# A change to a kernel

A Trainium2 kernel in raw Bass. Each change is traced through the code before it is run; then its result is given, and at the end why.

## The inputs

The reference program's inputs, by name, type and shape:

~~~text
L0_attn_x: float32 [2, 2048, 512]
L0_attn_wq_w: float32 [512, 512]
L0_attn_wq_b: float32 [512]
L0_attn_wk_w: float32 [512, 512]
L0_attn_wk_b: float32 [512]
L0_attn_wkl_w: float32 [512, 128]
L0_attn_wkl_b: float32 [128]
L0_attn_wv_w: float32 [512, 512]
L0_attn_wv_b: float32 [512]
L0_attn_wvl_w: float32 [512, 128]
L0_attn_wvl_b: float32 [128]
L0_attn_upk_w: float32 [16, 128, 32]
L0_attn_upk_b: float32 [16, 32]
L0_attn_upv_w: float32 [16, 128, 32]
L0_attn_upv_b: float32 [16, 32]
L0_attn_wo_w: float32 [512, 512]
L0_attn_wo_b: float32 [512]
L0_ffn_gate_w: float32 [8, 512]
L0_ffn_w_gate: float32 [8, 512, 352]
L0_ffn_w_up: float32 [8, 512, 352]
L0_ffn_w_down: float32 [8, 352, 512]
L0_ffn_sw_gate: float32 [512, 352]
L0_ffn_sw_up: float32 [512, 352]
L0_ffn_sw_down: float32 [352, 512]
~~~

## The kernel

This version passes the check below. Parts that the changes do not touch are left out, as marked.

~~~python
from contextlib import ExitStack
import concourse.bass as bass
from concourse import mybir
F32 = mybir.dt.float32
F32R = mybir.dt.float32r
I32 = mybir.dt.int32
U32 = mybir.dt.uint32
ALU = mybir.AluOpType
ACT = mybir.ActivationFunctionType
AX = mybir.AxisListType
P = 128
BATCH, SEQ, D = 2, 2048, 512
T = BATCH * SEQ
H, DH, DL = 16, 32, 128
KD = D // P
CH = 512
NCH = T // CH
CPB = SEQ // CH
TPC = CH // P
# ... lines 20 to 22 left out
FS = [(0, P), (P, P), (2 * P, F - 2 * P)]
NF = len(FS)
NT = T // P
class Alloc:
    def __init__(self, nc, ctx):
        self.nc, self.ctx = nc, ctx
    def sb(self, name, shape, dt=F32):
        return self.ctx.enter_context(self.nc.sbuf_tensor(name, shape, dt))
    def bank(self, name, cols=512, dt=F32):
        return self.ctx.enter_context(self.nc.psum_tensor(name, [P, cols], dt))
# ... lines 33 to 50 left out
def phase_project(nc, x, w, scratch):
    with ExitStack() as ctx:
        al = Alloc(nc, ctx)
# ... lines 54 to 75 left out
        tb = [al.bank(f"a_tb{n}") for n in range(KD)]
        ob = [al.bank(f"a_ob{n}") for n in range(4)]
# ... lines 78 to 99 left out
        s_st = al.sem("a_stored")
# ... lines 101 to 103 left out
        with nc.Block() as block:
            @block.sync
            def _(sp):
# ... lines 107 to 120 left out
                def store(c):
                    rows = "(k p) t -> p k t"
                    sp.wait_ge(s_out, c * NP + K0)
                    sp.dma_start(scratch["qh"][c].rearrange(rows, p=P), f32(qh[:])).then_inc(s_st, 16)
                    sp.dma_start(scratch["ql"][c].rearrange(rows, p=P), f32(ql[:])).then_inc(s_st, 16)
                    sp.wait_ge(s_out, c * NP + V0)
                    sp.dma_start(scratch["kh"][c].rearrange(rows, p=P), f32(kh[:])).then_inc(s_st, 16)
                    sp.dma_start(scratch["kl"][c].rearrange(rows, p=P), f32(kl[:])).then_inc(s_st, 16)
                    sp.wait_ge(s_out, c * NP + NP)
                    sp.dma_start(scratch["v"][c].rearrange("(t p) n -> p t n", p=P), vo[:]).then_inc(s_st, 16)
                    sp.wait_ge(s_st, c * 80 + 80)
# ... lines 132 to 134 left out
            @block.gpsimd
            def _(g):
                make_identity(g, ident, s_id, 0)
                g.memset(mhalf[:], -0.5).then_inc(s_vare, 1)
                def chunk(c, first=False):
# ... lines 140 to 143 left out
                    g.tensor_scalar(vare[:], mv[:, :, 1], EPS, None, ALU.add).then_inc(s_vare, 1)
# ... lines 145 to 149 left out
            @block.scalar
# ... lines 151 to 187 left out
            @block.vector
            def _(v):
# ... lines 190 to 208 left out
                def low(c, js):
                    for j in js:
                        if j < V0:
# ... lines 212 to 216 left out
                            ins = v.scalar_tensor_tensor(out=dst, in0=ob[j % 4][:], scalar=bias, in1=f32(hi), op0=ALU.add, op1=ALU.subtract)
                        else:
                            v.wait_ge(s_mm, c * NP + j + 1)
                            ins = v.tensor_tensor(vo[:, j - V0], ob[j % 4][:], vb[:], ALU.add)
# ... lines 221 to 226 left out
                v.tensor_tensor(bcol[:, 4, 2:4], ob[2][:, 0:2], bcol[:, 4, 0:2], ALU.add).then_inc(s_split, 1)
# ... lines 228 to 239 left out
            @block.tensor
            def _(pe):
# ... lines 242 to 271 left out
                def products(c, js, first=False):
                    for j in js:
                        if not (first and j < 4):
                            pe.wait_ge(s_out, c * NP + (j - 3 if j >= 4 else -((NP - 1 - j) % 4)))
                        bank = ob[j % 4][:]
                        if j < K0:
                            if j == 0:
                                pe.wait_ge(s_xl, c * KD + KD)
                            for k in range(KD):
                                wh, wl = ((fh[:, j, k], fl[:, j, k]) if j < Q0 else
                                          (wqh[:, k, (j - Q0) * P:(j - Q0 + 1) * P], wql[:, k, (j - Q0) * P:(j - Q0 + 1) * P]))
                                ins = mm3(nc, bank, wh, wl, xh[:, k], xl[:, k], k == 0, k == KD - 1)
                        elif j < V0:
                            m = j - K0
                            ins = mm3(nc, bank, uh[:, 0, m * P:(m + 1) * P], ul[:, 0, m * P:(m + 1) * P], lh[:, 0], ll[:, 0], True, True)
                        else:
                            t = j - V0
                            ins = mm3(nc, bank, lh[:, 1, t * P:(t + 1) * P], ll[:, 1, t * P:(t + 1) * P], uh[:, 1], ul[:, 1], True, True)
# ... lines 290 to 302 left out
HG = 4
PAIRS = 2
NQ = SEQ // CH
SCALE = 1.0 / DH ** 0.5
POOL_TILES = ((), (0, 1, 2, 4, 5), (0, 1, 2, 4, 5, 7, 8), (0, 1, 2, 4, 5, 7, 8, 10, 11, 12))
FINISH = (2, 4, 4, 2)
KRING = 6
def attention_steps():
    units = [(it, q) for it in range(NG) for q in range(NQ)]
    steps, first_step = [], []
    for u, (it, q) in enumerate(units):
# ... lines 314 to 317 left out
def key_chunk_before(it, j):
    before = NQ * it + j - KRING
    return divmod(before, NQ) if before >= 0 else None
def attention_plan(units, steps, first_step):
    stream, pending, turn_at = [], None, {}
    for u, (it, q) in enumerate(units):
# ... lines 324 to 328 left out
            stream.append(("turn", pending))
        stream += items[lag:]
        pending = u
    turn_at[pending] = len(stream)
    stream.append(("turn", pending))
    def cost(item):
        if item[0] == "turn":
            return 500
        _, u, t, h, c = item
        return 150 + min(CH, (TPC * units[u][1] + t + 1) * P - c * CH)
    def room(n):
        u, q, kt, p = steps[n]
        width = CH - max(kt - TPC * q, 0) * P
        work = 2 * max(width, 2 * P) + 100 * (kt >= TPC * q)
        if p:
            work += 4 * width
        elif kt not in POOL_TILES[q]:
            work += 4 * width
        return work
    costs = [cost(i) for i in stream]
    total = [0]
    for x in costs:
        total.append(total[-1] + x)
    rooms = [0]
    for n in range(len(steps)):
        rooms.append(rooms[-1] + room(n))
    released = []
    for u, (it, q) in enumerate(units):
        at = 0
        if it:
            at = first_step[u - NQ + 1] + 5
            kb = key_chunk_before(it, q)
            if kb is not None:
                at = max(at, first_step[NQ * kb[0] + NQ - 1] + 2 * TPC * (kb[1] + 1) + 5)
        released.append(at)
    due = [max(first_step[u] - 6, 0) for u in range(len(units))]
    start = turn_at[0] + 1
    upto, pos = [], start
    for n in range(len(steps)):
        slope = 0.0
        for u in range(len(units)):
            if turn_at[u] >= pos:
                slope = max(slope, (total[turn_at[u] + 1] - total[pos]) / max(rooms[due[u]] - rooms[n], 1400))
        upto_cost = slope * (rooms[n + 1] - rooms[n]) + (total[pos] if n == 0 else carry)
        while pos < len(stream) and total[pos] + costs[pos] / 2 < upto_cost:
            if stream[pos][0] == "max" and released[stream[pos][1]] > n:
                upto_cost = total[pos]
                break
            pos += 1
        carry = upto_cost
        upto.append(pos)
    turn_step = {}
    for n in range(len(steps)):
        for i in range(upto[n - 1] if n else start, upto[n]):
            if stream[i][0] == "turn":
                turn_step[stream[i][1]] = n
    for u in range(1, len(units)):
        assert turn_step[u] < first_step[u], (u, turn_step[u], first_step[u])
    return stream, start, upto, turn_at, turn_step
class Ahead:
    def __init__(self, al):
        self.wos, self.wob = al.sb("wo", [P, KD, D]), al.sb("wo_b", [P, D])
        self.gw = al.sb("gate_w", [P, KD, E])
        self.raw = (al.sb("sw_gu", [P, 2, KD, F]), al.sb("sw_d", [P, NF, D]))
        self.oin = al.sb("oin", [P, KD, CH])
        self.rin = al.sb("rin", [P, KD, CH])
def load_attention(dma, scratch, c, ahead):
    return dma(ahead.oin[:], scratch["oT"][bass.ds(c, 1)].rearrange("c (k p) t -> p (c k) t", p=P))
def load_rows(dma, x, c, xin):
    return dma(xin[:], x[bass.ds(c * CH, CH), :].rearrange("(t p) n -> p t n", p=P))
def load_reciprocals(dma, scratch, c, ahead):
    loads = []
    for j in range(H // KD):
        src = scratch["rsum"][bass.ds(c, 1), bass.ds(j, 1), :]
        src = bass.AP(src.tensor, src.offset, [[0, DH], [H // KD * CH, KD], [1, CH]])
        loads.append(dma(ahead.rin[j * DH:(j + 1) * DH], src))
    return loads
def batch_rows(scratch, name, b):
    return scratch[name][b * CPB:(b + 1) * CPB].rearrange("c h t -> (c h) t")
def phase_attention(nc, x, w, scratch, ahead):
# ... lines 409 to 415 stand in the diff
    for what in stream:
        maxes_before.append(maxes_before[-1] + (what[0] == "max"))
    pool_ops, one_ops = [], []
    for n, (u, q, kt, p) in enumerate(steps):
        if kt in POOL_TILES[q]:
            if kt != POOL_TILES[q][0]:
                pool_ops.append(n)
        elif p:
            one_ops.append(n)
    summed = [u for u, (it, q) in enumerate(units) if POOL_TILES[q]]
    def masked(n):
        u, q, kt, p = steps[n]
        return TPC * PAIRS * u + PAIRS * (kt - TPC * q) + p
    def item_shares(n):
        here, there = upto[n - 1] if n else start, upto[n]
        return [here + (there - here) * k // 3 for k in range(4)]
    def pool_count(n):
        u, q, kt, p = steps[n]
        if kt == POOL_TILES[q][0]:
            n += PAIRS * (POOL_TILES[q][1] - POOL_TILES[q][0])
        return pool_ops.index(n) + 1
    def pool_total(u):
        return sum(n < first_step[u + 1] for n in pool_ops)
    def ones_count(n):
        return one_ops.index(n + 1 - steps[n][3]) + 1
    def ones_total(u):
        return sum(n < first_step[u + 1] for n in one_ops)
    def key_slot(it, j):
        return (NQ * it + j) % KRING
    def unit_ending(n, offset):
        for u in range(NU):
            if first_step[u + 1] + (offset[units[u][1]] if isinstance(offset, tuple) else offset) == n:
                return u
        return None
    with ExitStack() as ctx:
        al = Alloc(nc, ctx)
        ident = al.sb("b_ident", [P, P])
        ones = al.sb("b_ones", [P, DH])
        qb = al.sb("b_q", [MROW + 1, HG, SEQ], F32R)
        kb = al.sb("b_k", [MROW + 1, HG, KRING * CH], F32R)
        vbuf = al.sb("b_v", [P, SEQ // P, HG * DH])
        pt = [al.sb(f"b_pt{n}", [P, 2, CH]) for n in range(NPB)]
        acc = [al.sb(f"b_acc{n}", [P, HG, CH]) for n in range(2)]
        mpart = [al.sb(f"b_mpart{n}", [P, TPC, HG, NQ]) for n in range(2)]
        mt = [al.sb(f"b_mt{n}", [P, TPC, MROW + 1]) for n in range(2)]
        rows = [al.sb(f"b_rows{n}", [MROW + 1, CH], F32R) for n in range(2)]
        ost = [al.sb(f"b_ost{n}", [P, CH]) for n in range(2)]
# ... lines 463 to 470 stand in the diff
        s_cst = al.sem("b_constants_made")
        s_set = al.sem("b_buffers_set")
        s_ahead = al.sem("b_weights_in")
        s_sum = al.sem("b_sums_in")
        s_rec = al.sem("b_reciprocals_made")
        s_rst = al.sem("b_reciprocals_stored")
        s_first = al.sem("b_chunk_in")
        s_q = [al.sem(f"b_q{j}_in") for j in range(NQ)]
        s_k = [[al.sem(f"b_k{j}_in{n}") for n in range(2)] for j in range(NQ)]
        s_v = [al.sem(f"b_v{j}_in") for j in range(NQ)]
        s_item = al.sem("b_item_made")
        s_red = al.sem("b_partial_max")
        s_mcol = al.sem("b_max_columns")
        s_turn = al.sem("b_max_rows")
        s_row = [al.sem(f"b_row{j}_in") for j in range(NQ)]
        s_st = al.sem("b_scores_made")
        s_msk = al.sem("b_scores_masked")
        s_exp = al.sem("b_exp_made")
        s_pv = al.sem("b_values_used")
        s_one = al.sem("b_ones_used")
        s_add = al.sem("b_pool_added")
        s_fin = al.sem("b_sums_finished")
        s_oev = al.sem("b_out_read")
        s_sev = al.sem("b_sums_read")
        s_ost = [al.sem(f"b_out_stored{n}") for n in range(2)]
        s_sst = [al.sem(f"b_sums_stored{n}") for n in range(2)]
        NCST = 7
        NSET = 3
        with nc.Block() as block:
            @block.gpsimd
            def _(g):
                make_identity(g, ident, s_cst, 0)
                g.memset(sooner[:], 0.0).then_inc(s_cst, 1)
                g.wait_ge(s_cst, 3)
                g.affine_select(out=sooner[:], in_=sooner[:], compare_op=ALU.is_ge, fill=-1e30, base=0,
                                pattern=[[1, P]], channel_multiplier=-1).then_inc(s_cst, 1)
                g.memset(ones[:], 1.0).then_inc(s_cst, 1)
                g.memset(later[:], 0.0).then_inc(s_cst, 1)
                g.wait_ge(s_cst, 6)
                g.affine_select(out=later[:, CH - P:], in_=later[:, CH - P:], compare_op=ALU.is_ge, fill=-1e30, base=0,
                                pattern=[[-1, P]], channel_multiplier=1).then_inc(s_cst, 1)
                for i, n in enumerate(pool_ops):
                    u, q, kt, p = steps[n]
                    f = summed.index(u)
                    out = acc[f % 2][:, 2 * p:2 * p + 2]
                    lo = max(kt - TPC * q, 0) * P
                    so_far = out
                    if kt == POOL_TILES[q][1]:
                        so_far = pt[(n - PAIRS * (kt - POOL_TILES[q][0])) % NPB][:]
                        if f >= 2:
# ... lines 521 to 527 stand in the diff
            @block.sync
            def _(sp):
                def load_q(it, j):
                    b, g = divmod(it, GPB)
                    for n, name in enumerate(("qh", "ql", "qh")):
                        src = scratch[name][b * CPB + j, g * P:(g + 1) * P, :].rearrange("(h d) t -> d h t", h=HG)
                        sp.dma_start(f32(qb[n * DH:(n + 1) * DH, :, j * CH:(j + 1) * CH]), src).then_inc(s_q[j], 16)
                def load_k(it, j):
                    b, g = divmod(it, GPB)
                    at = key_slot(it, j) * CH
                    for n, name in enumerate(("kh", "kh", "kl")):
                        src = scratch[name][b * CPB + j, g * P:(g + 1) * P, :].rearrange("(h d) t -> d h t", h=HG)
                        sp.dma_start(f32(kb[n * DH:(n + 1) * DH, :, at:at + CH]), src).then_inc(s_k[j][it % 2], 16)
                def load_v(it, j):
                    b, g = divmod(it, GPB)
                    src = scratch["v"][b * CPB + j, :, g * P:(g + 1) * P].rearrange("(t k) d -> k t d", k=P)
                    sp.dma_start(vbuf[:, TPC * j:TPC * (j + 1), :], src).then_inc(s_v[j], 16)
                def turn_rows(u):
                    it, q = units[u]
                    sp.wait_ge(s_turn, u + 1)
                    src = f32(rows[u % 2][0:MROW + 1:DH, :])
                    sp.dma_start(f32(qb[MROW:MROW + 1, :, q * CH:(q + 1) * CH]), src).then_inc(s_row[q], 16)
                def store_out(u):
                    it, q = units[u]
                    b, g = divmod(it, GPB)
                    sp.wait_ge(s_oev, u + 1)
                    sp.dma_start(scratch["oT"][b * CPB + q, g * P:(g + 1) * P, :], ost[u % 2][:]).then_inc(s_ost[u % 2], 16)
                def store_sums(u):
                    it, q = units[u]
                    b, g = divmod(it, GPB)
                    sp.wait_ge(s_sev, u + 1)
                    sp.dma_start(scratch["sums"][b * CPB + q, g * HG:(g + 1) * HG, :], sst[u % 2][0:MROW + 1:DH, :]).then_inc(s_sst[u % 2], 16)
                def load_weights():
                    sp.dma_start(ahead.wos[:], w["wo_w"].rearrange("(k p) n -> p k n", p=P)).then_inc(s_ahead, 16)
                    sp.dma_start(ahead.wob[:], broadcast_rows(w["wo_b"], D)).then_inc(s_ahead, 16)
                    with nc.allow_non_contiguous_dma(reason="router weights as columns"):
                        for k in range(KD):
                            sp.dma_start(ahead.gw[:, k], w["gate_w"][:, k * P:(k + 1) * P].rearrange("e p -> p e")).then_inc(s_ahead, 16)
                    load_ffn(sp.dma_start, FfnRaw(ahead.raw), w["sw_gate"], w["sw_up"], w["sw_down"], s_ahead)
                for j in range(NQ):
                    load_q(0, j)
                    load_k(0, j)
                    if j == 0:
                        load_v(0, 0)
                for j in range(1, NQ):
                    load_v(0, j)
                load_k(1, 0)
                load_k(1, 1)
                turn_rows(0)
                for n in range(NS):
                    u, q, kt, p = steps[n]
                    it = units[u][0]
# ... lines 580 to 586 stand in the diff
                            load_k(*divmod(later, NQ))
# ... lines 588 to 594 stand in the diff
                            turn_rows(s)
                    at = n - 4
                    if at >= 0:
                        vu, vq, vkt, vp = steps[at]
                        if vq == NQ - 1 and vkt % TPC == TPC - 1 and vp and units[vu][0] + 1 < NG:
                            sp.wait_ge(s_pv, (at + 1) // 2)
                            load_v(units[vu][0] + 1, vkt // TPC)
                    done = unit_ending(n, 3)
                    if done is not None:
                        store_out(done)
                    done = unit_ending(n, tuple(f + 2 for f in FINISH))
                    if done is not None:
                        store_sums(done)
                    if n == first_step[NQ * (NG - 3)]:
                        load_weights()
                    if n == first_step[NQ * (NG - 1)]:
                        for k in range(2):
                            sp.wait_ge(s_ost[k], 16 * CPB * GPB // 2)
                            sp.wait_ge(s_sst[k], 16 * CPB * GPB // 2)
                        sp.dma_start(sums[:], batch_rows(scratch, "sums", 0)).then_inc(s_sum, 16)
                        load_attention(sp.dma_start, scratch, 0, ahead).then_inc(s_first, 16)
                    if n == first_step[NQ * NG - 1]:
                        sp.wait_ge(s_rec, 1)
                        sp.dma_start(batch_rows(scratch, "rsum", 0), rsum[:]).then_inc(s_rst, 16)
                        sp.wait_ge(s_rst, 16)
                        for ins in load_reciprocals(sp.dma_start, scratch, 0, ahead):
                            ins.then_inc(s_first, 16)
                store_out(NU - 1)
                store_sums(NU - 1)
                sp.wait_ge(s_first, 16 * (1 + H // KD))
                sp.wait_ge(s_ahead, 16 * (2 + KD + 4))
                for k in range(2):
                    sp.wait_ge(s_ost[k], 16 * NU // 2)
                    sp.wait_ge(s_sst[k], 16 * NU // 2)
            @block.vector
            def _(v):
                def partial_max(i):
                    _, u, t, h, c = stream[i]
                    q = units[u][1]
                    w = min(CH, (TPC * q + t + 1) * P - c * CH)
# ... lines 635 to 641 stand in the diff
                    if (t, h, c) == (TPC - 1, HG - 1, q):
                        v.wait_ge(s_red, maxes_before[i + 1])
                        v.tensor_reduce(mt[u % 2][:, :, 0:MROW + 1:DH], mpart[u % 2][:, :, :, 0:q + 1],
                                        AX.X, ALU.max, negate=True).then_inc(s_mcol, 1)
                v.memset(f32(kb[MROW:MROW + 1]), 1.0).then_inc(s_set, 1)
                for n in range(2):
                    v.memset(mt[n][:], 0.0).then_inc(s_set, 1)
                v.wait_ge(s_set, NSET)
                v.wait_ge(s_cst, NCST)
                for i in range(start):
                    if stream[i][0] == "max":
                        partial_max(i)
# ... lines 654 to 662 stand in the diff
                        if stream[i][0] == "max":
                            partial_max(i)
                    if steps[n][2] >= TPC * steps[n][1]:
                        mask(n)
                    for i in range(some, there):
                        if stream[i][0] == "max":
                            partial_max(i)
                    if n == first_step[NQ * NG - 2]:
                        v.wait_ge(s_sum, 16)
                        v.reciprocal(rsum[:], sums[:]).then_inc(s_rec, 1)
            @block.scalar
            def _(act):
# ... lines 675 to 684 stand in the diff
                        if steps[before][2] in POOL_TILES[steps[before][1]]:
# ... lines 686 to 693 stand in the diff
                        act.wait_ge(s_row[units[u - 2][1]], 16 * (units[u - 2][0] + 1))
                    act.activation(rows[u % 2][:], mxb[turn_at[u] % NMX][0:MROW + 1, :], ACT.Copy).then_inc(s_turn, 1)
                def read_out(u):
                    act.wait_ge(s_pv, first_step[u + 1] // 2)
                    if u >= 2:
                        act.wait_ge(s_ost[u % 2], 16 * (u // 2))
                    act.activation(ost[u % 2][:], ob[:], ACT.Copy).then_inc(s_oev, 1)
                def read_sums(u):
                    if u in summed:
                        act.wait_ge(s_fin, summed.index(u) + 1)
                    else:
                        act.wait_ge(s_one, ones_total(u))
                    if u >= 2:
                        act.wait_ge(s_sst[u % 2], 16 * (u // 2))
                    act.activation(sst[u % 2][:], sb[:], ACT.Copy).then_inc(s_sev, 1)
                copy_rows(0)
                for n in range(NS):
                    for u in range(NU):
                        if turn_step.get(u) == n:
                            copy_rows(u)
                    exps(n)
                    done = unit_ending(n, 1)
                    if done is not None:
                        read_out(done)
                    done = unit_ending(n, FINISH)
                    if done is not None:
                        read_sums(done)
                read_out(NU - 1)
                read_sums(NU - 1)
            @block.tensor
            def _(pe):
                def item(i):
                    what = stream[i]
                    bank = mxb[i % NMX]
                    if i >= NMX:
                        if stream[i - NMX][0] == "max":
                            pe.wait_ge(s_red, maxes_before[i - NMX + 1])
                        else:
                            pe.wait_ge(s_turn, stream[i - NMX][1] + 1)
                    if what[0] == "max":
                        _, u, t, h, c = what
                        it, q = units[u]
                        w = min(CH, (TPC * q + t + 1) * P - c * CH)
                        if (t, h, c) == (0, 0, 0):
                            pe.wait_ge(s_q[q], 48 * (it + 1))
                        if (t, h) == (0, 0) and c == q:
                            pe.wait_ge(s_k[c][it % 2], 48 * (it // 2 + 1))
                        at = key_slot(it, c) * CH
                        ins = pe.matmul(bank[:, 0:max(w, 2 * P)], qb[0:KR, h, q * CH + t * P:q * CH + (t + 1) * P],
                                        kb[0:KR, h, at:at + max(w, 2 * P)], start=True, stop=True)
                        ins.then_inc(s_item, 1)
                    else:
                        u = what[1]
                        pe.wait_ge(s_mcol, u + 1)
                        for t in range(TPC):
                            ins = pe.transpose(bank[0:MROW + 1, t * P:(t + 1) * P], mt[u % 2][:, t, :], ident[:])
                        ins.then_inc(s_item, 1)
                def score(n, j):
                    u, q, kt, p = steps[n]
# ... lines 753 to 774 stand in the diff
                        pe.wait_ge(s_v[q], 16 * (it + 1))
                    for h in range(HG):
                        ins = pe.matmul(ob[h * DH:(h + 1) * DH, lo:], vbuf[:, kt, h * DH:(h + 1) * DH],
                                        pt[(2 * m + h // 2) % NPB][:, h % 2, lo:],
                                        start=(kt == 0), stop=(kt == TPC * q + TPC - 1))
                    ins.then_inc(s_pv, 1)
                def count_ones(m):
                    u, q, kt, _ = steps[2 * m]
                    if kt in POOL_TILES[q]:
                        return
                    lo = max(kt - TPC * q, 0) * P
                    begin = min(k for k in range(TPC * (q + 1)) if k not in POOL_TILES[q])
                    if kt == begin and u:
                        pe.wait_ge(s_sev, u)
                    for h in range(HG):
                        ins = pe.matmul(sb[h * DH:(h + 1) * DH, lo:], ones[:],
                                        pt[(2 * m + h // 2) % NPB][:, h % 2, lo:],
                                        start=(kt == begin), stop=(kt == TPC * q + TPC - 1 and not POOL_TILES[q]))
                    ins.then_inc(s_one, 1)
                def finish(u):
                    pe.wait_ge(s_add, pool_total(u))
                    for h in range(HG):
                        ins = pe.matmul(sb[h * DH:(h + 1) * DH, :], ones[:], acc[summed.index(u) % 2][:, h],
                                        start=False, stop=True)
                    ins.then_inc(s_fin, 1)
                pe.wait_ge(s_cst, NCST)
                pe.wait_ge(s_set, NSET)
                for i in range(start):
                    item(i)
                for n in range(NS):
                    here, *some = item_shares(n)
                    score(n, 0)
                    for i in range(here, some[0]):
                        item(i)
                    if n % 2 == 0 and n >= 4:
                        count_ones((n - 4) // 2)
                    if n % 2 and n >= 3:
                        values((n - 3) // 2)
                    for i in range(some[0], some[1]):
                        item(i)
                    score(n, 1)
                    for i in range(some[1], some[2]):
                        item(i)
                    done = unit_ending(n, FINISH)
                    if done is not None and done in summed:
                        finish(done)
                values(NS // 2 - 1)
                count_ones(NS // 2 - 2)
                count_ones(NS // 2 - 1)
                finish(NU - 1)
class FfnRaw:
    def __init__(self, raw):
        self.gu, self.d = raw
class FfnWeights:
    def __init__(self, al, name, raw=None):
        if raw is None:
            raw = (al.sb(f"{name}_gu", [P, 2, KD, F]), al.sb(f"{name}_d", [P, NF, D]))
        self.gu, self.d = raw
        self.guh, self.gul = al.sb(f"{name}_guh", [P, 2, KD, F], F32R), al.sb(f"{name}_gul", [P, 2, KD, F], F32R)
        self.dh, self.dl = al.sb(f"{name}_dh", [P, NF, D], F32R), al.sb(f"{name}_dl", [P, NF, D], F32R)
    def down_parts(self):
        w = FS[-1][1]
        return [(self.d[:, 0:NF - 1], self.dh[:, 0:NF - 1], self.dl[:, 0:NF - 1]),
                (self.d[0:w, NF - 1], self.dh[0:w, NF - 1], self.dl[0:w, NF - 1])]
def load_ffn(dma, wt, gate, up, down, sem):
    dma(wt.gu[:, 0], gate.rearrange("(k p) f -> p k f", p=P)).then_inc(sem, 16)
    dma(wt.gu[:, 1], up.rearrange("(k p) f -> p k f", p=P)).then_inc(sem, 16)
    dma(wt.d[:, 0:NF - 1], down[0:(NF - 1) * P].rearrange("(k p) n -> p k n", p=P)).then_inc(sem, 16)
    dma(wt.d[0:FS[-1][1], NF - 1], down[(NF - 1) * P:F]).then_inc(sem, 16)
def gate_up(nc, bank, wt, which, f, xh, xl):
    lo, w = FS[f]
    for k in range(KD):
        ins = mm3(nc, bank[0:w, :], wt.guh[:, which, k, lo:lo + w], wt.gul[:, which, k, lo:lo + w],
                  xh[:, k], xl[:, k], k == 0, k == KD - 1)
    return ins
def down(nc, bank, wt, hh, hl, t, slices=range(NF)):
    for f in slices:
        w = FS[f][1]
        ins = mm3(nc, bank, hh[0:w, f, t * P:(t + 1) * P], hl[0:w, f, t * P:(t + 1) * P],
                  wt.dh[0:w, f], wt.dl[0:w, f], f == 0, f == NF - 1)
    return ins
def phase_shared(nc, x, scratch, ahead):
    with ExitStack() as ctx:
        al = Alloc(nc, ctx)
# ... lines 859 to 882 left out
        ab = [al.bank(f"c_ab{n}") for n in range(2)]
        lb = al.bank("c_lb")
        fb = [al.bank(f"c_fb{n}") for n in range(5)]
# ... lines 886 to 921 left out
        with nc.Block() as block:
            @block.sync
# ... lines 924 to 960 left out
            @block.gpsimd
            def _(g):
                make_identity(g, ident, s_cst, 0)
                g.memset(mhalf[:], -0.5).then_inc(s_cst, 1)
                def before_norm(c, first=False):
# ... lines 966 to 970 left out
                    for t in range(TPC):
                        ins = g.tensor_tensor(xw[:, t], xin[:, t], wob[:], ALU.add)
                    ins.then_inc(s_xw, 1)
                    wait_apart(g, s_var, c * TPC + TPC, s_gpass)
                    g.tensor_scalar(vare[:], mv[:, :, 1], EPS, None, ALU.add).then_inc(s_vare, 1)
# ... lines 976 to 981 left out
            @block.scalar
            def _(act):
# ... lines 984 to 1011 left out
                for raw, hi, lo in wt.down_parts():
# ... lines 1013 to 1027 left out
            @block.vector
            def _(v):
# ... lines 1030 to 1032 left out
                def residual(c, first=False):
# ... lines 1034 to 1036 left out
                    for t in range(TPC):
                        v.wait_ge(s_at, c * TPC + t + 1)
                        v.tensor_tensor(x1[:, t], ab[t % 2][:], xw[:, t], ALU.add).then_inc(s_x1, 1)
# ... lines 1040 to 1072 left out
                def add_shared(c, ts, first=False):
# ... lines 1074 to 1076 left out
                    for t in ts:
                        v.wait_ge(s_dn, c * TPC + t + 1)
                        v.tensor_tensor(acc[:, t], fb[(2 * NF + t) % 5][:], x1k[:, t], ALU.add).then_inc(s_acc, 1)
# ... lines 1080 to 1085 left out
                for raw, hi, lo in wt.down_parts():
                    v.tensor_tensor(lo, raw, f32(hi), ALU.subtract).then_inc(s_wl, 1)
# ... lines 1088 to 1111 left out
            @block.tensor
# ... lines 1113 to 1190 left out
def phase_route(nc, keep, w, scratch):
    with ExitStack() as ctx:
        al = Alloc(nc, ctx)
# ... lines 1194 to 1197 left out
        before = al.sb("d_before", [P, P])
# ... lines 1199 to 1220 left out
        pre, tob = al.bank("d_pre"), al.bank("d_totals")
        idb = al.bank("d_idb")
# ... lines 1223 to 1232 left out
        with nc.Block() as block:
            @block.vector
            def _(v):
# ... lines 1236 to 1242 left out
                def over(ap, n, axis):
                    return ap.unsqueeze(axis).to_broadcast([P, n, E] if axis == 1 else [P, ap.shape[1], n])
# ... lines 1245 to 1247 left out
                for n in range(2):
# ... lines 1249 to 1253 left out
                    if n == 0:
                        step(v.scalar_tensor_tensor(out=both[:], in0=oh[0][:], scalar=-3e38, in1=lg[:], op0=ALU.mult, op1=ALU.add))
                        src = both
                step(v.tensor_tensor(both[:], oh[0][:], oh[1][:], ALU.add), "both")
# ... lines 1258 to 1260 left out
                for e in range(E):
                    step(v.tensor_tensor_scan(cum[:, :, e], ones[:, 0:NT], tot[:, :, e], 0.0, ALU.mult, ALU.add))
                step(v.tensor_tensor(cmp1[:], steps[:], over(cum[:, NT - 1, :], T // SLOTS, 2), ALU.is_lt))
                step(v.tensor_reduce(nb[:], cmp1[:], AX.X, ALU.add))
                step(v.tensor_tensor_scan(endb[:], ones[:, 0:E], nb[:], 0.0, ALU.mult, ALU.add))
# ... lines 1266 to 1268 left out
                step(v.tensor_reduce(ebf[:], cmp2[:], AX.X, ALU.add))
# ... lines 1270 to 1272 left out
                step(v.tensor_tensor(cum[:], cum[:], over(startb[:], NT, 1), ALU.add))
                step(v.tensor_tensor(cum[:], pre[:, 0:NT * E].rearrange("p (t e) -> p t e", t=NT), cum[:], ALU.add))
                for n in range(2):
                    step(v.tensor_tensor(a[:], cum[:], oh[n][:], ALU.mult))
                    step(v.tensor_reduce(slotf[n][:], a[:], AX.X, ALU.add))
# ... lines 1278 to 1282 left out
                for n in range(2):
                    wide = [P, NT, NC]
                    step(v.tensor_tensor(at_col[n][:], column[:].unsqueeze(1).to_broadcast(wide),
                                         high[n][:].unsqueeze(2).to_broadcast(wide), ALU.is_equal), f"column{n}")
                    if n:
                        step(v.tensor_tensor(at_col[n][:], at_col[n][:], tok[:].unsqueeze(2).to_broadcast(wide), ALU.mult))
                    step(v.tensor_tensor(at_lane[n][:], lane[:].unsqueeze(1).to_broadcast([P, NT, P]),
                                         low[n][:].unsqueeze(2).to_broadcast([P, NT, P]), ALU.is_equal), f"placed{n}")
                v.wait_ge(s_ex, 1)
                step(v.tensor_scalar(den[:], ex[:], 1.0, None, ALU.add))
# ... lines 1293 to 1296 left out
            @block.sync
# ... lines 1298 to 1303 left out
            @block.gpsimd
            def _(g):
# ... lines 1306 to 1320 left out
                g.tensor_tensor(at_col[0][:], at_col[0][:], tok[:].unsqueeze(2).to_broadcast([P, NT, NC]), ALU.mult).then_inc(s_first, 1)
            @block.scalar
            def _(act):
                act.wait_ge(s_v, marks["gap"])
                act.activation(ex[:], ex[:], ACT.Exp).then_inc(s_ex, 1)
            @block.tensor
# ... lines 1327 to 1345 left out
def phase_experts(nc, keep, w, scratch):
    with ExitStack() as ctx:
        al = Alloc(nc, ctx)
# ... lines 1349 to 1357 left out
        tbk = [al.bank(f"e_tb{n}") for n in range(2)]
        fb = [al.bank(f"e_fb{n}") for n in range(2 * NF)]
# ... lines 1360 to 1383 left out
        with nc.Block() as block:
            @block.sync
# ... lines 1386 to 1402 left out
            @block.gpsimd
# ... lines 1404 to 1414 left out
            @block.scalar
            def _(act):
                def split(b, n, some, first=False):
# ... lines 1418 to 1421 left out
                    for raw, hi, lo in parts(n)[some]:
# ... lines 1423 to 1447 left out
            @block.vector
            def _(v):
                def split(b, n, some):
                    for j, (raw, hi, lo) in list(enumerate(parts(n)))[some]:
                        v.wait_ge(s_wh, b * WP + j + 1)
                        v.tensor_tensor(lo, raw, f32(hi), ALU.subtract).then_inc(s_wl, 1)
# ... lines 1454 to 1478 left out
            @block.tensor
# ... lines 1480 to 1508 left out
def phase_combine(nc, keep, scratch, out):
    RING = 4
    with ExitStack() as ctx:
        al = Alloc(nc, ctx)
# ... lines 1513 to 1520 left out
        with nc.Block() as block:
            @block.gpsimd
# ... lines 1523 to 1530 left out
            @block.sync
# ... lines 1532 to 1537 left out
            @block.scalar
# ... lines 1539 to 1544 left out
            @block.vector
            def _(v):
                for t in range(NT):
# ... lines 1548 to 1552 left out
                    v.scalar_tensor_tensor(out=mid[:], in0=y[0][n][:], scalar=keep["weight"][0][:, t:t + 1], in1=acc[n][:],
                                           op0=ALU.mult, op1=ALU.add).then_inc(s_m, 1)
# ... lines 1555 to 1557 left out
                    v.scalar_tensor_tensor(out=res[n][:], in0=y[1][n][:], scalar=keep["weight"][1][:, t:t + 1], in1=mid[:],
                                           op0=ALU.mult, op1=ALU.add).then_inc(s_r, 1)
# ... lines 1560 to 1566 left out
    def dram(name, shape, dt=F32):
        return nc.dram_tensor(name, shape, dt, kind="Internal").ap()
# ... lines 1569 to 1583 left out
        al = Alloc(nc, ctx)
# ... lines 1585 to 1601 left out
    arrays, ins = {}, {}
# ... lines 1603 to 1605 left out
        ins[name] = nc.dram_tensor(f"in_{name}_dram", a.shape, _mybir.dt.from_np(a.dtype), kind="ExternalInput").ap()
    shape, dtype = _OUTS[0]
# ... lines 1608 to 1611 left out
~~~

## The check

Each version is built for the chip and then run in the instruction-level simulator with its race detector on. The run must end, and the outputs must be finite and agree with the reference within bounds. A version can fail by a data race, a semaphore race, a deadlock, NaN or inf, wrong values, a read of memory that it has not written, or a refusal by the build. The simulator fills memory that was never written with NaN and refuses most reads of bytes that still belong to an earlier tile.

## Change 1, to the kernel above

~~~diff
--- before.py
+++ after.py
@@ -409,7 +409,7 @@
     units, steps, first_step = attention_steps()
     stream, start, upto, turn_at, turn_step = attention_plan(units, steps, first_step)
     NS, NU = len(steps), len(units)
-    NPB, NST, NMX = 8, 2, 2
+    NPB, NST, NMX = 8, 3, 3
     KR = HG * DH - DH
     MROW = KR
     maxes_before = [0]
@@ -463,8 +463,8 @@
         sst = [al.sb(f"b_sst{n}", [P, CH]) for n in range(2)]
         sooner = al.sb("b_sooner", [P, P])
         later = al.sb("b_later", [P, CH])
-        unread = [al.sb(f"b_unread{n}", [P, CH], mybir.dt.bfloat16) for n in range(2)]
-        stb = [al.bank(f"b_st{n}", 2 * CH) for n in range(NST)]
+        unread = [al.sb(f"b_unread{n}", [P, CH], mybir.dt.bfloat16) for n in range(NMX)]
+        stb = al.bank("b_st", NST * CH)[:].rearrange("k (n q) -> k n q", n=NST)
         mxb = [al.bank(f"b_mx{n}") for n in range(NMX)]
         ob, sb = al.bank("b_ob"), al.bank("b_sb")
         sums, rsum = al.sb("b_sums", [CPB * H, CH]), al.sb("b_rsum", [CPB * H, CH])
@@ -521,7 +521,7 @@
                             g.wait_ge(s_fin, f - 1)
                     else:
                         g.wait_ge(s_add, i - 1)
-                    g.wait_ge(s_exp, n + 1)
+                    g.wait_ge(s_exp, 2 * n + 2)
                     if kt == POOL_TILES[q][1]:
                         assert lo == 0
                     g.tensor_tensor(out[:, :, lo:], so_far[:, :, lo:], pt[n % NPB][:, :, lo:], ALU.add).then_inc(s_add, 1)
@@ -580,7 +580,7 @@
                     if n and kt == 0 and p == 0:
                         jt, j = units[u - 1]
                         if jt + 1 < NG:
-                            sp.wait_ge(s_st, n)
+                            sp.wait_ge(s_st, 2 * n)
                             load_q(jt + 1, j)
                         later = NQ * jt + j + KRING
                         if j == NQ - 1 and later < NG * NQ:
@@ -588,7 +588,7 @@
                     if q == NQ - 1 and kt % TPC == 0 and p == 0 and kt:
                         later = NQ * it + kt // TPC - 1 + KRING
                         if later < NG * NQ:
-                            sp.wait_ge(s_st, n)
+                            sp.wait_ge(s_st, 2 * n)
                             load_k(*divmod(later, NQ))
                     for s in range(NU):
                         if turn_step.get(s) == n:
@@ -635,7 +635,7 @@
                     v.wait_ge(s_item, i + 1)
                     part = mpart[u % 2][:, t, h, c:c + 1]
                     if c == q:
-                        v.tensor_tensor_reduce(unread[i % 2][:, 0:w], mxb[i % NMX][:, 0:w], later[:, CH - w:], 1.0, -3e38,
+                        v.tensor_tensor_reduce(unread[i % NMX][:, 0:w], mxb[i % NMX][:, 0:w], later[:, CH - w:], 1.0, -3e38,
                                                ALU.add, ALU.max, part).then_inc(s_red, 1)
                     else:
                         v.tensor_reduce(part, mxb[i % NMX][:, 0:w], AX.X, ALU.max).then_inc(s_red, 1)
@@ -654,9 +654,16 @@
                 def mask(n):
                     u, q, kt, p = steps[n]
                     d = kt - TPC * q
-                    block = stb[n % NST][:].rearrange("k (h q) -> k h q", h=2)[:, :, d * P:(d + 1) * P]
-                    v.wait_ge(s_st, n + 1)
-                    v.tensor_tensor(block, block, sooner[:].unsqueeze(1).to_broadcast([P, 2, P]), ALU.add).then_inc(s_msk, 1)
+                    b0 = 2 * n % NST
+                    v.wait_ge(s_st, 2 * n + 2)
+                    if b0 + 1 < NST:
+                        block = stb[:, b0:b0 + 2, d * P:(d + 1) * P]
+                        v.tensor_tensor(block, block, sooner[:].unsqueeze(1).to_broadcast([P, 2, P]), ALU.add).then_inc(s_msk, 1)
+                    else:
+                        for b in (b0, 0):
+                            block = stb[:, b, d * P:(d + 1) * P]
+                            ins = v.tensor_tensor(block, block, sooner[:], ALU.add)
+                        ins.then_inc(s_msk, 1)
                 for n in range(NS):
                     here, _, some, there = item_shares(n)
                     for i in range(here, some):
@@ -675,10 +682,6 @@
                 def exps(n):
                     u, q, kt, p = steps[n]
                     lo = max(kt - TPC * q, 0) * P
-                    if kt >= TPC * q:
-                        act.wait_ge(s_msk, masked(n) + 1)
-                    else:
-                        act.wait_ge(s_st, n + 1)
                     before = n - NPB
                     if before >= 0:
                         act.wait_ge(s_pv, before // 2 + 1)
@@ -686,8 +689,12 @@
                             act.wait_ge(s_add, pool_count(before))
                         else:
                             act.wait_ge(s_one, ones_count(before))
-                    act.activation(pt[n % NPB][:, :, lo:], stb[n % NST][:].rearrange("k (h q) -> k h q", h=2)[:, :, lo:],
-                                   ACT.Exp, scale=SCALE).then_inc(s_exp, 1)
+                    for j in range(2):
+                        if kt >= TPC * q:
+                            act.wait_ge(s_msk, masked(n) + 1)
+                        else:
+                            act.wait_ge(s_st, 2 * n + j + 1)
+                        act.activation(pt[n % NPB][:, j, lo:], stb[:, (2 * n + j) % NST, lo:], ACT.Exp, scale=SCALE).then_inc(s_exp, 1)
                 def copy_rows(u):
                     act.wait_ge(s_item, turn_at[u] + 1)
                     if u >= 2:
@@ -753,22 +760,19 @@
                     it = units[u][0]
                     d = kt - TPC * q
                     lo = min(max(d, 0) * P, 2 * P)
-                    if j == 0:
-                        if n >= NST:
-                            pe.wait_ge(s_exp, n - NST + 1)
-                        if kt == 0 and p == 0:
-                            pe.wait_ge(s_row[q], 16 * (it + 1))
+                    if 2 * n + j >= NST:
+                        pe.wait_ge(s_exp, 2 * n + j - NST + 1)
+                    if kt == 0 and p == 0 and j == 0:
+                        pe.wait_ge(s_row[q], 16 * (it + 1))
                     at = key_slot(it, kt // TPC) * CH + kt % TPC * P
                     h = 2 * p + j
-                    ins = pe.matmul(stb[n % NST][:, j * CH + lo:(j + 1) * CH], kb[:, h, at:at + P],
-                                    qb[:, h, q * CH + lo:(q + 1) * CH], start=True, stop=True)
-                    if j:
-                        ins.then_inc(s_st, 1)
+                    pe.matmul(stb[:, (2 * n + j) % NST, lo:], kb[:, h, at:at + P],
+                              qb[:, h, q * CH + lo:(q + 1) * CH], start=True, stop=True).then_inc(s_st, 1)
                 def values(m):
                     u, q, kt, _ = steps[2 * m]
                     it = units[u][0]
                     lo = max(kt - TPC * q, 0) * P
-                    pe.wait_ge(s_exp, 2 * m + 2)
+                    pe.wait_ge(s_exp, 4 * m + 4)
                     if kt == 0 and u:
                         pe.wait_ge(s_oev, u)
                     if q == kt // TPC and kt % TPC == 0:
~~~

### Trace

1. The diff, in order:
   - `NPB, NST, NMX` goes from 8, 2, 2 to 8, 3, 3.
   - `unread` gets NMX buffers. `stb` becomes one PSUM tensor of 3·512 columns viewed as `[k, n, q]`.
   - gpsimd's wait on `s_exp` becomes 2n+2.
   - sync's two waits on `s_st` become 2n.
   - `unread` is indexed by `i % NMX`.
   - `mask` waits for 2n+2 and takes either one two-slot block or two single-slot blocks.
   - `exps` runs two activations per step, each with its own wait and increment; the `pt` reuse waits now come first.
   - `score` waits and increments `s_st` per head.
   - `values` waits for `s_exp` at 4m+4.

2. PSUM space. Before: 2·2 score banks + 2 + `ob` + `sb` = 8. After: 3 + 3 + 1 + 1 = 8 banks. The Trainium skill's PSUM page gives 8 banks of 2 KiB, with one matmul output confined to one. A slot is 512·4 = 2048 bytes and `stb` is the first bank allocation, so `stb[:, s, lo:]` stays in one bank. Space fits exactly.

3. SBUF grows by 512·2 = 1024 bytes. In bytes per partition:
   - ident 512, ones 128, qb 32768, kb 49152, vbuf 8192, pt 32768, acc 16384, mpart 512, mt 3104: 143520.
   - rows, ost, sst 12288, sooner 512, later 2048, unread 3072, sums and rsum 4096: 165536 in all.
   - `Ahead`: 8192 + 2048 + 6144 + 8192 + 8192 = 32768, plus 16E + 32F.

   `FS` has three slices, the last F-256 wide; at most 128 makes F at most 384, so 32F is at most 12288. The sum is 210592 + 16E. Against about 212,800 that leaves about 2,200 bytes less 16E. E is defined in unseen lines; `[P, NT*E]` with NT = 32 in one 512-column bank caps E at 16, which is 256 bytes. It fits on the printed allocations.

4. Score slot reuse. Head index s = 2n+j uses bank s%3 and waits `s_exp >= s-2`, meaning exp of s-3 is complete. n=0: s=0,1 without wait. n=1: s=2 in bank 2 without wait; s=3 in bank 0 waits for 1, exp of s=0. n=2: s=4 in bank 1 waits for 2. Last step, NS = 8·80 = 640: s=1279 waits for 1277, exp of 1276, the same bank. Each increment of `s_exp` comes from one activation in order. WAR is closed.

5. Can `mask` meet a PE write or an ACT read? Mask n touches banks of 2n and 2n+1 after `s_st >= 2n+2`. n=0: `b0`=0, slots 0:2. n=1: `b0`=2, the else branch, banks 2 and 0. n=2: `b0`=1, slots 1:3. PE's next, s=2n+2, writes the third bank; s=2n+3 waits for exp of 2n, which waits for `s_msk >= masked(n)+1`. ACT's leftover read is of 2n-1, also the third bank. There is no collision.

6. In the else branch only the second add increments `s_msk`. Does that cover the first? The Trainium skill's tensor-engine page calls the VectorE queue strict FIFO, and neither add reads the other's output, so the skill's warning about a same-engine read-after-write does not bite. Completion of the second follows the first's. The increment stays one per masked step, so `masked` counts correctly. Each add has one PSUM input and the SBUF tile `sooner`, both on all partitions.

7. Bytes read by `exps`: diagonal d=3 has score `lo` = 256, while the exp starts at 384 and the mask covers 384:512. All were written by the matmul. For j=0 unmasked, `s_st >= 2n+1` covers head 2n; j=1 waits for 2n+2. `pt[n % 8]` is overwritten only after the `s_pv` and `s_add`/`s_one` waits, now ahead of both activations.

8. Readers of `pt`. gpsimd at n waits for 2n+2, both halves. `values(m)` reads steps 2m and 2m+1, whose last exp is 2(2m+1)+2 = 4m+4, matching. `count_ones(m)` runs at iteration 2m+4, after `values(m)` at 2m+3; at the tail `values(NS // 2 - 1)` precedes both last calls. Covered.

9. sync: `s_st >= 2n` at step n means every score of steps below n has finished, what n meant before. Printed lines hold no other wait on `s_st` or `s_exp` left in the old unit.

10. `mxb` with three banks. Item i waits for item i-3: `s_red >= maxes_before[i-2]` if it is a max, else `s_turn`. i=3 waits for item 0's reduce; a turn at position t is protected by item t+3. `unread[i % 3]`: vector's `s_item >= i+4` for item i+3 implies PE saw the reduce of i. For `mpart` and `mt`, unit u+2's items come after turn u, which waited `s_mcol >= u+1`. All close.

11. Deadlock, in the new tight place: `score(n, 1)` waits for exp of 2n-2, step n-1's first half. That needs mask(n-1), which needs `s_st >= 2n`, already issued by PE. Vector performs items up to share 2 before mask n, and PE issues exactly those before `score(n, 1)`. A turn item in iteration n needs ACT only up to step n-1, while `copy_rows` stands before `exps(n)`. `exps(n-1)` needs `values` of step n-9, issued near iteration n-6.

12. Unit edges. `values` for a new unit at iteration F+3 (F the first step) waits for `s_oev`; ACT's `read_out` follows `exps(F+1)`, whose scores are issued by iteration F+1, and its `s_pv` comes from iteration F+1. `read_sums` for a unit of q=0 follows `exps(F+2)` and its last ones at iteration F+2 precede `score(F+2, 1)`. `finish(u)` at the end of its iteration needs exps only from earlier steps. No cycle appears.

13. The riskiest new access is the wrapped mask over banks 2 and 0 with one increment; `ins.then_inc(s_msk, 1)` on the later instruction of a FIFO engine, plus the exp wait on `s_msk`, closes it. SBUF slack is the second worry, with about 2 KiB left. No fault was found, so a pass is forecast.

Verdict before the run: it passes the check (chance of passing: 88 in 100).

### Result

The version passed the check. It also gave the right result on a Trainium2 chip.

## Why change 1 passed

A near version failed with a data race:

~~~text
RaceCondition: Single-core race (core 0)
WRITE(b_unread0) without proper synchronization with prior op WRITE(b_unread0) which is DVE instruction #249, but this WRITE is only synchronized with DVE instructions through #248.
[cut]
~~~

From that version to this one:

~~~diff
--- before.py
+++ after.py
@@ -464,5 +464,5 @@
         sooner = al.sb("b_sooner", [P, P])
         later = al.sb("b_later", [P, CH])
-        unread = [al.sb(f"b_unread{n}", [P, CH], mybir.dt.bfloat16) for n in range(2)]
+        unread = [al.sb(f"b_unread{n}", [P, CH], mybir.dt.bfloat16) for n in range(NMX)]
         stb = al.bank("b_st", NST * CH)[:].rearrange("k (n q) -> k n q", n=NST)
         mxb = [al.bank(f"b_mx{n}") for n in range(NMX)]
@@ -636,5 +636,5 @@
                     part = mpart[u % 2][:, t, h, c:c + 1]
                     if c == q:
-                        v.tensor_tensor_reduce(unread[i % 2][:, 0:w], mxb[i % NMX][:, 0:w], later[:, CH - w:], 1.0, -3e38,
+                        v.tensor_tensor_reduce(unread[i % NMX][:, 0:w], mxb[i % NMX][:, 0:w], later[:, CH - w:], 1.0, -3e38,
                                                ALU.add, ALU.max, part).then_inc(s_red, 1)
                     else:
@@ -655,8 +655,14 @@
                     u, q, kt, p = steps[n]
                     d = kt - TPC * q
-                    one, two = sorted((2 * n + j) % NST for j in range(2))
-                    block = stb[:, one:two + 1:two - one, d * P:(d + 1) * P]
+                    b0 = 2 * n % NST
                     v.wait_ge(s_st, 2 * n + 2)
-                    v.tensor_tensor(block, block, sooner[:].unsqueeze(1).to_broadcast([P, 2, P]), ALU.add).then_inc(s_msk, 1)
+                    if b0 + 1 < NST:
+                        block = stb[:, b0:b0 + 2, d * P:(d + 1) * P]
+                        v.tensor_tensor(block, block, sooner[:].unsqueeze(1).to_broadcast([P, 2, P]), ALU.add).then_inc(s_msk, 1)
+                    else:
+                        for b in (b0, 0):
+                            block = stb[:, b, d * P:(d + 1) * P]
+                            ins = v.tensor_tensor(block, block, sooner[:], ALU.add)
+                        ins.then_inc(s_msk, 1)
                 for n in range(NS):
                     here, _, some, there = item_shares(n)
~~~

With three `mxb` banks, item i on the PE waits only for the reduce of item i-3: `pe.wait_ge(s_red, maxes_before[i - NMX + 1])`. `partial_max(i)` then waits `v.wait_ge(s_item, i + 1)`, so this chain shows the Vector engine's own earlier writes complete only through item i-3; the one further wait in `partial_max`, on `s_red`, comes only at a unit's last max item.

`unread[i % NMX]` repeats every three items, exactly the distance that this chain covers. Where item i-3 is a turn it writes no `unread`, and the wait made for item i-3 already covered item i-6.

The near version kept `unread[i % 2]` with two buffers while `NMX` was 3. Buffer 0 was rewritten two items later, beyond the chain. The message says this: a second WRITE(b_unread0) is synchronised with DVE only through #248, but the prior write is #249. Which items those ids are is likely, not printed.

In the kernel before the change `NMX` was 2, so `i % 2` matched the bank distance and the wait for item i-2 protected it. The rule comes from the message: on the Vector engine, a rewrite by the same engine still needs a synchronised path to the prior write. The mask rewrite also differs between the versions, but the visible part of the message does not name `stb`; whether the strided block had a fault is not run separately.

The trace in hindsight. The forecast was right. Step 10 decided it: for `unread[i % 3]`, "`s_item >= i+4` for item i+3 implies PE saw the reduce of i". The near version's `unread[i % 2]` was rewritten two items later, sooner than that chain covers. Step 13 ranked the wrapped mask as riskiest, while the known near failure lay in `unread`. Recounted: 1276 % 3 = 1279 % 3 = 1, 640 steps, 210592 + 16E bytes. Step 3 rested on left-out lines for F and E, and step 2 on the allocation order. The pass settles both space doubts, and under the detector the single increment after the two wrapped adds. The chip run gave the right result, which agrees with step 6.

To carry over. When a change deepens a ring of banks whose waits also order another buffer's reuse, check that every buffer leaning on that chain, even a write-only scratch on one engine, repeats no sooner than the new wait distance.
